# A change to a kernel

A Trainium2 kernel in raw Bass. Each change is traced through the code before it is run; then its result is given, and at the end why.

## The inputs

From the reference program:

~~~python
kernel_name = 'mk_xattn_ffn_d1_seqx_r4_6feb5a'
~~~

The reference program's inputs, by name, type and shape:

~~~text
x: float32 [4, 1024, 256]
ctx_1024: float32 [4, 154, 256]
mask_SxS2_bk0: bool [1024, 154]
L0_xattn_Wq: float32 [256, 256]
L0_xattn_bq: float32 [256]
L0_xattn_Wk: float32 [256, 256]
L0_xattn_bk: float32 [256]
L0_xattn_Wv: float32 [256, 256]
L0_xattn_bv: float32 [256]
L0_ffn_gate_w: float32 [16, 256]
L0_ffn_w_gate: float32 [16, 256, 128]
L0_ffn_w_up: float32 [16, 256, 128]
L0_ffn_w_down: float32 [16, 128, 256]
L0_ffn_sw_gate: float32 [256, 128]
L0_ffn_sw_up: float32 [256, 128]
L0_ffn_sw_down: float32 [128, 256]
~~~

## The kernel

This version passes the check below. Parts that the changes do not touch are left out, as marked.

~~~python
from contextlib import ExitStack
import concourse.bass as bass
from concourse import mybir
ALU = mybir.AluOpType
ACT = mybir.ActivationFunctionType
AX_X = mybir.AxisListType.X
F32 = mybir.dt.float32
F32R = mybir.dt.float32r
U32 = mybir.dt.uint32
U8 = mybir.dt.uint8
P = 128
LN_EPS = 1e-5
NORM_EPS = 1e-12
MASKED = -3e38
HI, LO = 0, 1
PE_AT = dict(scores=(0, .5), attend=(5.5, 6), logits=(12,), turn_z=(12.5,), turn_c=(14.5,))
ACT_AT = dict(exps=(1.5, 2), probs_hi=(5,), t2_hi=(11.5,), read_z=(12.5,), tanh_scores=(13,), combine_rows=(15,))
DVE_AT = dict(maxes=(.5, 1.5), swap_p=(2.5,), sum_reciprocal=(3.5,), probs_lo=(5,), residual=(6, 6.5),
              ln2=(6.5, 7), ln2_scale=(8, 8.5), swap_x2=(8.5,), t2_lo=(11.5,), sum_logits=(13,), top_eight=(13.5,),
# ... lines 20 to 27 stand in the diff
    B, S, D = x.shape
    KEYS = ctx.shape[1]
    E, _, H = w_gate.shape
    TOK = 512
    TILES = TOK // P
    HALF = TOK // 2
    CHUNKS = B * S // TOK
    KD = D // P
    NE = E + 1
    TAIL = KEYS - P
    PAD = 32
    STACK = 3 * PAD
    KROW = P + PAD
    PAIRS = E // 2
    PLACES = 4
    WCOLS = 2 * KD * H + D
# ... lines 44 to 56 left out
    with ExitStack() as stack:
        def sb(name, shape, dt=F32):
            return stack.enter_context(nc.sbuf_tensor(name, shape, dt))
        def sem(name):
            return stack.enter_context(nc.semaphore(name))
# ... lines 62 to 74 left out
        bvb = sb("bvb", [P, D])
        keep = sb("keep", [P, S // P, KEYS])
        minus_half = sb("minus_half", [P, TILES])
        xin = sb("xin", [P, TILES, D])
# ... lines 79 to 117 left out
        wv_in = x2[:, 1, KD:2 * KD, :]
        wq_in = x2[:, 0, KD:2 * KD, :]
        wq_sum = top8[:, 0, 0:2 * KD]
        wqT = hidden[:, 0, 1, :].rearrange("p (m d) -> p m d", m=KD)
        bq_rep = hidden[:, 1, 0, 0:KD * P].rearrange("p (k m) -> p k m", k=KD)
        ctxTt = hidden[:, 1, 1, 0:KD * B * PAD].rearrange("p (k c) -> p k c", k=KD)
        gw_n = zT[0:E, 0:D]
        mask_in = cT[:].bitcast(U8)[:, 0:S // P * KEYS].rearrange("p (t k) -> p t k", k=KEYS)
        def banks(name):
            return stack.enter_context(nc.psum_tensor(name, [P, 2, 512], F32))
        gate_ps, up_ps, y_ps, f_ps = (banks(n) for n in ("gate_ps", "up_ps", "y_ps", "f_ps"))
        (ctx0_loaded, ctx1_loaded, wk_loaded, wq_loaded, wv_loaded, bk_loaded, bq_loaded, gw_loaded, mask_loaded,
         bv_loaded, x_half, x_loaded, stored, c_stored, x_blocked, p_stored, p_moved, t_stored, t_moved) = (
            sem(n) for n in ("ctx0_loaded", "ctx1_loaded", "wk_loaded", "wq_loaded", "wv_loaded", "bk_loaded",
                             "bq_loaded", "gw_loaded", "mask_loaded", "bv_loaded", "x_half", "x_loaded", "stored", "c_stored",
                             "x_blocked", "p_stored", "p_moved", "t_stored", "t_moved"))
# ... lines 134 to 150 stand in the diff
                             "rest_set", "picked", "combined", "c_turned", "c_read", "bn_step", "pool_step", "std_step",
                             "norm_step"))
        (gate_done, up_done, tanh_done, silu_done, prod_done, h_done, h_hi, h_lo, down_done, y_half, y_added) = (
            sem(n) for n in ("gate_done", "up_done", "tanh_done", "silu_done", "prod_done", "h_done",
                             "h_hi", "h_lo", "down_done", "y_half", "y_added"))
        FREE = 2
        POOL_SPLITS = (0, 1, 6, 8, 10, 12, 14, 16)
        EARLY = 5
        def upto(c, per, k):
            return c * per + k
        def due(table, step, at):
            return [part for part, place in enumerate(table[step]) if place == at]
        def slot(c, e):
            return (NE * c + e) % 2
        def nxt(c, e):
            return (c, e) if e < NE else (c + 1, e - NE)
# ... lines 167 to 176 left out
        def _(sp):
# ... lines 178 to 188 left out
            def load_x(c):
                sp.wait_ge(x2_made, upto(c - 1, 2, 2))
                sp.dma_start(xin[:], x_rows[c]).then_inc(x_loaded, 16)
# ... lines 192 to 198 left out
            def store_probs(c):
                sp.wait_ge(p_swapped, c)
# ... lines 201 to 209 left out
            def move_tokens(c):
                sp.wait_ge(x2_swapped, upto(c - 1, KD, KD))
# ... lines 212 to 218 left out
            def spread(c, pair):
                if pair >= PLACES:
                    sp.wait_ge(h_done, upto(c, NE, 2 * (pair - PLACES) + 3 + FREE))
                else:
# ... lines 223 to 225 left out
                    if c == 0 and pair == 0:
                        sp.wait_ge(ctx_turned, 3)
                        sp.wait_ge(gate_scaled, 1)
                        sp.wait_ge(gate_summed, 1)
                    if c == 0 and pair == 1:
                        sp.wait_ge(a_made, 3)
                        sp.wait_ge(brow_made, 2)
                    if c == 0 and pair == 2:
                        sp.wait_ge(v_made, B)
                sp.dma_start(cb[:, pair % PLACES].rearrange("p a t -> p (a t)"),
                             c_rows[2 * pair:2 * pair + 2, :].rearrange("a t -> (a t)").partition_broadcast(P)) \
                    .then_inc(cb_loaded[pair % PLACES], 16)
            def store(c):
                sp.wait_ge(y_added, upto(c, 2, 2 + FREE))
                sp.dma_start(out_rows[c], x2[:, c % 2]).then_inc(stored, 16)
            def store_last():
                for q in range(2):
                    sp.wait_ge(y_added, upto(CHUNKS - 1, 2, q + 1 + FREE))
# ... lines 244 to 250 stand in the diff
                                     vt[b * PAD:(b + 1) * PAD, part, :].bitcast(F32)) \
                            .then_inc(vt_loaded, 16)
            sp.sem_inc(stored, 16 * FREE)
            sp.dma_start(ctx_main[:, 0, :], ctx[0, 0:P, :]).then_inc(ctx0_loaded, 16)
            sp.dma_start(xin[:, 0:2, :], x_rows[0][:, 0:2, :]).then_inc(x_half, 16)
            sp.wait_ge(tail_zeroed, 1)
            for b in range(B):
                sp.dma_start(ctx_tail[PAD * b:PAD * b + TAIL, :], ctx[b, P:KEYS, :]).then_inc(ctx0_loaded, 16)
            sp.dma_start(bk_col[:], bk.rearrange("(k p) -> p k", p=P), allow_slow_non_contiguous=True) \
                .then_inc(bk_loaded, 16)
            sp.dma_start(bq_col[:], bq.rearrange("(k p) -> p k", p=P), allow_slow_non_contiguous=True) \
                .then_inc(bq_loaded, 16)
            sp.dma_start(mask_in[:], mask.rearrange("(t p) k -> p t k", p=P)).then_inc(mask_loaded, 16)
            sp.dma_start(xin[:, 2:4, :], x_rows[0][:, 2:4, :]).then_inc(x_loaded, 16)
            sp.dma_start(ctx_main[:, 1:B, :], ctx[1:B, 0:P, :].rearrange("b p d -> p b d")).then_inc(ctx1_loaded, 16)
            sp.dma_start(wv_in, Wv.rearrange("(k p) e -> p k e", p=P)).then_inc(wv_loaded, 16)
            sp.dma_start(gw_in, gate_w).then_inc(gw_loaded, 16)
            sp.dma_start(bvb[:], bv.partition_broadcast(P)).then_inc(bv_loaded, 16)
# ... lines 269 to 316 left out
        def _(pe):
            mm = nc.tensor.matmul
            turn = nc.tensor.transpose
            def three_pass(ps, pairs, first, last):
                for i, ((lh, ll), (rh, rl)) in enumerate(pairs):
                    mm(ps, lh, rh, start=first and i == 0, stop=False)
                    mm(ps, lh, rl, start=False, stop=False)
                    ins = mm(ps, ll, rh, start=False, stop=last and i == len(pairs) - 1)
# ... lines 325 to 329 left out
            def turn_ctx_first():
                pe.wait_ge(ctx0_loaded, 16 * (1 + B))
                for k in range(KD):
                    turn(y_ps[:, 0, k * P:(k + 1) * P], ctx_main[:, 0, k * P:(k + 1) * P], ident[:])
                for k in range(KD):
                    ins = turn(y_ps[:, 0, (KD + k) * P:(KD + k + 1) * P], ctx_tail[:, k * P:(k + 1) * P], ident[:])
# ... lines 336 to 351 left out
            def keys_first():
                pe.wait_ge(wk_loaded, 16)
                pe.wait_ge(ctxT_read, 2)
                for m in range(KD):
                    for k in range(KD):
                        ins = mm(y_ps[:, 1, m * KEYS:(m + 1) * KEYS], wk_in[:, k, m * P:(m + 1) * P],
                                 ctxT[:, k, 0, 0:KEYS], start=k == 0, stop=k == KD - 1)
                ins.then_inc(kt_made, 1)
            def keys_rest(m):
                if m == 0:
                    pe.wait_ge(ctxT_read, 5)
                else:
                    pe.wait_ge(brow_scaled, 1)
                for k in range(KD):
                    ins = mm((y_ps, up_ps)[m][:, 1, 0:REST].rearrange("p (b c) -> p b c", c=KEYS),
# ... lines 367 to 375 left out
            def keys_by_wq_rest(k):
                if k == 0:
                    pe.wait_ge(a_read, 1)
                else:
                    pe.wait_ge(brow_scaled, 2)
                for m in range(KD):
                    ins = mm((gate_ps, y_ps)[k][:, 1, 0:REST], wqT[:, m, k * P:(k + 1) * P], KT[:, m, KEYS:B * KEYS],
                             start=m == 0, stop=m == KD - 1)
                ins.then_inc(a_made, 1)
            def bias_row_first():
                pe.wait_ge(bq_spread, 1)
                pe.wait_ge(kt_read, 2)
                for m in range(KD):
                    ins = mm(up_ps[:, 1, 0:KEYS], bq_rep[:, m, :], KT[:, m, 0:KEYS], start=m == 0, stop=m == KD - 1)
                ins.then_inc(brow_made, 1)
            def bias_row_rest():
                pe.wait_ge(kt_read, 4)
                for m in range(KD):
                    ins = mm(y_ps[:, 1, 0:REST], bq_rep[:, m, :], KT[:, m, KEYS:B * KEYS], start=m == 0,
                             stop=m == KD - 1)
                ins.then_inc(brow_made, 1)
            def value_tails():
                pe.wait_ge(wv_loaded, 16)
                pe.wait_ge(ctxT_read, 3)
                for k in range(KD):
                    ins = mm(y_ps[:, 0, D:2 * D], ctxTt[:, k, :], wv_in[:, k, :], start=k == 0, stop=k == KD - 1)
                ins.then_inc(vt_made, 1)
# ... lines 403 to 409 stand in the diff
                    pe.wait_ge(c_read, 1)
                for k in range(KD):
                    ins = mm(to, ctxT[:, k, b, 0:P], wv_in[:, k, :], start=k == 0, stop=k == KD - 1)
                ins.then_inc(v_made, 1)
            def turn_router():
                pe.wait_ge(gate_scaled, 1)
                for k in range(KD):
                    ins = turn(up_ps[:, 0, k * E:(k + 1) * E], gw_n[:, k * P:(k + 1) * P], ident[0:E, 0:E])
                ins.then_inc(gate_turned, 1)
            def turn_half(src, turned, q):
                for k in range(KD):
                    for j in js(q):
                        ins = turn(f_ps[:, q, k * HALF + (j % 2) * P:k * HALF + (j % 2 + 1) * P],
                                   src[:, j, k * P:(k + 1) * P], ident[:])
                ins.then_inc(turned, 1)
            def turn_x_first(q):
                pe.wait_ge((x_half, x_loaded)[q], 16)
                turn_half(xin, t1_turned, q)
# ... lines 428 to 430 left out
            def scores(c, q):
                if c == 0:
                    pe.wait_ge(t1_read, q + 1)
                else:
                    pe.wait_ge(x_swapped, c)
# ... lines 436 to 439 left out
                if c == 1:
                    pe.wait_ge(v_lo, B - 1 + q)
# ... lines 442 to 445 left out
                for j in js(q):
                    to = f_ps[:, q, (j % 2) * KEYS:(j % 2 + 1) * KEYS]
                    for k in range(KD):
                        ins = mm(to, xs[:, k, j * P:(j + 1) * P], A[:, c // 2, k, :], start=k == 0, stop=k == KD - 1)
                ins.then_inc(scored, 1)
            def turn_p_first(q):
                pe.wait_ge(exped, 2 * (q + 1))
                pe.wait_ge(pads_set, 1)
                for j in js(q):
                    turn(f_ps[:, q, (j % 2) * P:(j % 2 + 1) * P], att[:, j, 0:P], ident[:])
                for j in js(q):
                    ins = turn(f_ps[0:PAD, q, HALF + (j % 2) * P:HALF + (j % 2 + 1) * P], att[:, j, P:KROW], ident[:])
                ins.then_inc(p_turned, 1)
            def attend(c, q):
                pe.wait_ge(p_hi, of_probs(c, 6, 3, 3 * (q + 1) if c == 0 else 3))
                pe.wait_ge(p_lo, of_probs(c, 4, 2, 2 * (q + 1) if c == 0 else 2))
                if c % 2 == 0:
                    pe.wait_ge(v_hi, c // 2 + 1)
                    pe.wait_ge(v_lo, c // 2 + 1)
                if c == 2:
                    pe.wait_ge(vt_loaded, 16 * 3 * (B - 1))
                par, b = c % 2, c // 2
                for j in js(q):
                    to = f_ps[:, q, (j % 2) * D:(j % 2 + 1) * D]
# ... lines 470 to 474 left out
            def logits(c):
# ... lines 476 to 480 left out
                for k in range(KD):
                    mm(f_ps[0:2 * E, 0, :], G[:, k, :], xT[:, par, HI, k, :], start=k == 0, stop=False)
                for k in range(KD):
                    ins = mm(f_ps[0:E, 0, :], G[:, k, 0:E], xT[:, par, LO, k, :], start=False, stop=k == KD - 1)
                ins.then_inc(routed_z, 1)
            def turn_z(c):
                pe.wait_ge(z_read, upto(c, 1, 1))
                turn(f_ps[:, 0, 0:TILES * 2 * E], zT[:, 0:P], ident[:]).then_inc(z_turned, 1)
            def turn_c(c):
                pe.wait_ge(combined, upto(c, 1, 1))
                turn(f_ps[0:TILES * E, 1, 0:P], cw.rearrange("p j e -> p (j e)"), ident[:]).then_inc(c_turned, 1)
            def first_of(c, e, ps, col, free, done):
# ... lines 493 to 504 left out
                ins = three_pass(ps[:, i, :], [((W[:, e, HI, col + k * H:col + (k + 1) * H],
# ... lines 506 to 515 left out
            def down(c, e):
# ... lines 517 to 519 left out
                if e == 0:
                    pe.wait_ge(y_added, upto(c, 2, FREE))
                    if c == 0:
                        pe.wait_ge(v_lo, 2)
                        pe.wait_ge(a_read, 3)
                for j in range(TILES):
                    t = slice(j * P, (j + 1) * P)
                    ins = three_pass(y_ps[:, j // 2, (j % 2) * D:(j % 2 + 1) * D],
# ... lines 528 to 533 left out
            def front(at, c):
                for part in due(PE_AT, "scores", at):
                    scores(c, part)
                for part in due(PE_AT, "attend", at):
                    attend(c, part)
                if due(PE_AT, "logits", at):
                    logits(c)
                if due(PE_AT, "turn_z", at):
                    turn_z(c)
                if due(PE_AT, "turn_c", at):
# ... lines 544 to 558 left out
            values(0, y_ps[:, 0, 0:D])
# ... lines 560 to 566 left out
            values(1, y_ps[:, 0, 0:D])
# ... lines 568 to 579 left out
            values(2, f_ps[:, 0, 0:D])
            gate(0, 2)
            up(0, 2)
            values(3, f_ps[:, 1, 0:D])
# ... lines 584 to 598 left out
        def _(act):
# ... lines 600 to 603 left out
            def read_ctx_first():
                act.wait_ge(ctx_turned, 1)
                af(ctxT[:, :, 0, 0:P], y_ps[:, 0, 0:D].rearrange("p (k c) -> p k c", k=KD), ACT.Copy) \
                    .then_inc(ctxT_read, 1)
                af(ctxT[:, :, :, P:KROW], y_ps[:, 0, D:2 * D].rearrange("p (k b c) -> p k b c", k=KD, b=B), ACT.Copy) \
                    .then_inc(ctxT_read, 1)
            def read_ctx_tails():
                af(ctxTt, y_ps[:, 0, D:2 * D].rearrange("p (k c) -> p k c", k=KD), ACT.Copy).then_inc(ctxT_read, 1)
# ... lines 612 to 626 left out
            def read_keys_first():
                act.wait_ge(bk_loaded, 16)
                act.wait_ge(kt_made, 1)
                for m in range(KD):
                    af(KT[:, m, 0:KEYS], y_ps[:, 1, m * KEYS:(m + 1) * KEYS], ACT.Identity, bias=bk_col[:, m:m + 1]) \
                        .then_inc(kt_read, 1)
            def read_keys_rest(m):
                act.wait_ge(kt_made, 2 + m)
                af(KT[:, m, KEYS:B * KEYS], (y_ps, up_ps)[m][:, 1, 0:REST], ACT.Identity, bias=bk_col[:, m:m + 1]) \
                    .then_inc(kt_read, 1)
            def read_a_first():
                act.wait_ge(a_made, 1)
                af(A[:, 0, :, :], gate_ps[:, 1, 0:KD * KEYS].rearrange("p (k q) -> p k q", k=KD), ACT.Copy,
                   scale=SCALE).then_inc(a_read, 1)
            def read_a_rest(k):
                act.wait_ge(a_made, 2 + k)
                af(A[:, 1:B, k, :], (gate_ps, y_ps)[k][:, 1, 0:REST].rearrange("p (b q) -> p b q", q=KEYS), ACT.Copy,
                   scale=SCALE).then_inc(a_read, 1)
            def bias_row_first():
                act.wait_ge(brow_made, 1)
                af(brow[:, 0:KEYS], up_ps[:, 1, 0:KEYS], ACT.Copy, scale=SCALE).then_inc(brow_scaled, 1)
            def bias_row_rest():
# ... lines 649 to 662 stand in the diff
                af(gw_n, gw_in, ACT.Square, accum_out=gsq[:, 0:1]).then_inc(gate_summed, 1)
            def router_hi():
                act.wait_ge(gate_turned, 1)
                af(G[:, :, 0:E], up_ps[:, 0, 0:KD * E].rearrange("p (k e) -> p k e", k=KD), ACT.Copy) \
                    .then_inc(gate_split, 1)
            def split_hi(e):
                act.wait_ge(staged[e % STAGES], 48 * (e // STAGES + 1))
                af(W[:, e, HI, :], stage[:, e % STAGES, :], ACT.Copy).then_inc(w_hi, 1)
            def read_t1_first(q):
                act.wait_ge(t1_turned, q + 1)
                af(xs[:, :, q * HALF:(q + 1) * HALF], f_ps[:, q, :].rearrange("p (k t) -> p k t", k=KD), ACT.Copy) \
                    .then_inc(t1_read, 1)
            def t2_hi_first(q):
                act.wait_ge(t2_turned, q + 1)
                af(xT[:, 0, HI, :, q * HALF:(q + 1) * HALF], f_ps[:, q, :].rearrange("p (k t) -> p k t", k=KD),
                   ACT.Copy).then_inc(t2_hi, 1)
# ... lines 679 to 682 left out
            def exps(c, q):
                act.wait_ge(maxed, upto(c, 2, q + 1))
                for j in js(q):
                    af(att[:, j, 0:KEYS], att[:, j, 0:KEYS], ACT.Exp, bias=nmax[:, j:j + 1],
                       accum_out=esum[:, j:j + 1]).then_inc(exped, 1)
            def probs_hi_first(q):
                act.wait_ge(p_turned, q + 1)
                t = slice(q * HALF, (q + 1) * HALF)
                af(xT[:, 0, HI, 0, t], f_ps[:, q, 0:HALF], ACT.Copy).then_inc(p_hi, 1)
                af(ptail[0:PAD, t], f_ps[0:PAD, q, HALF:2 * HALF], ACT.Copy).then_inc(p_hi, 1)
# ... lines 693 to 699 left out
            def read_z(c):
                act.wait_ge(routed_z, upto(c, 1, 1))
                for j in range(TILES):
                    ins = af(zT[j * 2 * E:(j + 1) * 2 * E, 0:P], f_ps[0:2 * E, 0, j * P:(j + 1) * P], ACT.Copy)
# ... lines 704 to 710 left out
            def combine_rows(c):
# ... lines 712 to 716 left out
                af(cT[0:TILES * E, 0:P], f_ps[0:TILES * E, 1, 0:P], ACT.Copy).then_inc(c_read, 1)
# ... lines 718 to 737 left out
            def front(at, c):
                for part in due(ACT_AT, "exps", at):
                    exps(c, part)
                if due(ACT_AT, "probs_hi", at):
                    write_probs_hi(c)
                if due(ACT_AT, "t2_hi", at):
                    write_t2_hi(c)
                if due(ACT_AT, "read_z", at):
                    read_z(c)
                if due(ACT_AT, "tanh_scores", at):
                    tanh_scores(c)
                if due(ACT_AT, "combine_rows", at):
                    combine_rows(c)
            act.sem_inc(h_hi, FREE)
            load_weights()
            read_ctx_first()
            read_t1_first(0)
            read_keys_first()
            write_keep(0, 2)
            write_wqT()
            read_ctx_tails()
            bias_row_first()
            router_norms()
            read_a_first()
            read_t1_first(1)
            write_keep(2, 4)
            read_ctx_rest(0)
            read_ctx_rest(1)
# ... lines 766 to 783 stand in the diff
            read_a_rest(0)
            split_hi(4)
            read_z(0)
            tanh_scores(0)
            tanh_gate(0, 0)
            read_a_rest(1)
            tanh_gate(0, 1)
            combine_rows(0)
            hidden_hi(0, 0)
            write_v_hi(2, f_ps[:, 0, 0:D])
            for c in range(CHUNKS):
                ahead = c + 1 < CHUNKS
                for s in range(NE):
                    if s + 2 < NE or ahead:
                        tanh_gate(c, s + 2)
                    if c == 0 and s == 0:
                        write_v_hi(3, f_ps[:, 1, 0:D])
# ... lines 801 to 808 left out
        @block.vector
        def _(dve):
            V_ = nc.vector
            def spread_bq():
                dve.wait_ge(bq_loaded, 16)
                dve.wait_ge(consts_set, 1)
                for m in range(KD):
                    ins = V_.tensor_scalar(bq_rep[:, m, :], ident[:], 0.0, bq_col[:, m:m + 1], ALU.mult, ALU.add)
                ins.then_inc(bq_spread, 1)
            def write_v_lo(b, ps):
                dve.wait_ge(v_hi, b + 1)
                V_.tensor_tensor(V[:, b, LO, :], ps, V[:, b, HI, :].bitcast(F32), ALU.subtract).then_inc(v_lo, 1)
            def mean_wq():
                dve.wait_ge(wq_turned, 1)
                V_.tensor_reduce(wq_sum[:, 0:KD], gate_ps[:, 0, :].rearrange("p (m d) -> p m d", m=KD), AX_X, ALU.add) \
# ... lines 824 to 834 stand in the diff
                dve.wait_ge(gate_inv, 1)
                V_.tensor_scalar(gw_n, gw_in, gsq[:, 2:3], None, ALU.mult).then_inc(gate_scaled, 1)
            def router_lo():
                dve.wait_ge(gate_split, 1)
                V_.tensor_tensor(G[:, :, E:2 * E], up_ps[:, 0, 0:KD * E].rearrange("p (k e) -> p k e", k=KD),
                                 G[:, :, 0:E].bitcast(F32), ALU.subtract).then_inc(gate_split, 1)
            def add_bias_first(q):
                dve.wait_ge(keep_set, q + 1)
                dve.wait_ge(brow_scaled, 1)
                V_.tensor_tensor(keepb[:, 2 * q:2 * q + 2, :], keep[:, 2 * q:2 * q + 2, :],
                                 brow[:, 0:KEYS].unsqueeze(1).broadcast_to([P, 2, KEYS]), ALU.add) \
                    .then_inc(bias_first, 1)
            def split_lo(e):
                dve.wait_ge(w_hi, e + 1)
                V_.tensor_tensor(W[:, e, LO, :], stage[:, e % STAGES, :], W[:, e, HI, :].bitcast(F32),
                                 ALU.subtract).then_inc(w_lo_dve, 1)
            def ln_stats(src, first, done, c, q):
                for j in js(q):
                    ins = V_.bn_stats(stats[:, j, :], src[:, j, :])
                ins.then_inc(bn_step, 1)
                dve.wait_ge(bn_step, upto(c, 4, q + 1 if first else q + 3))
                for j in js(q):
                    ins = V_.bn_aggr(meanvar[:, j, :], stats[:, j, :])
                ins.then_inc(done, 1)
            def ln_scale(src, rstd_ready, done, c, q):
                dve.wait_ge(rstd_ready, upto(c, 2, q + 1))
                for j in js(q):
                    ins = V_.tensor_scalar(xn[:, j, :], src[:, j, :], meanvar[:, j, 0:1], rstd[:, j:j + 1],
                                           ALU.subtract, ALU.mult)
                ins.then_inc(done, 1)
            def ln1(c, q):
# ... lines 866 to 871 left out
                ln_stats(xin, True, ln1_stats, c, q)
            def swap_x(c):
                dve.wait_ge(x_blocked, upto(c - 1, 64, 64))
                V_.transpose(xs[:].rearrange("p k t -> p (k t)"), blocks[:]).then_inc(x_swapped, 1)
            def swap_p(c):
                dve.wait_ge(exped, upto(c, TILES, TILES))
                V_.transpose(p_blocks, att[:].rearrange("t j (b r) -> t r j b", b=SQ)).then_inc(p_swapped, 1)
            def swap_x2(c):
                dve.wait_ge(ln2_done, upto(c, 2, 2))
                for k in range(KD):
                    V_.transpose(t_blocks[:, :, k], xn[:, :, k * P:(k + 1) * P].rearrange("t j (b r) -> t r j b", b=SQ)) \
                        .then_inc(x2_swapped, 1)
            def t2_lo_first(q):
                dve.wait_ge(t2_hi, q + 1)
                t = slice(q * HALF, (q + 1) * HALF)
                V_.tensor_tensor(xT[:, 0, LO, :, t], f_ps[:, q, :].rearrange("p (k t) -> p k t", k=KD),
                                 xT[:, 0, HI, :, t].bitcast(F32), ALU.subtract).then_inc(t2_lo, 1)
            def write_t2_lo(c):
                for k in range(KD):
                    dve.wait_ge(t2_hi, upto(c, 2, k + 1))
                    V_.tensor_tensor(xT[:, c % 2, LO, k, :], tT[:, k, :], xT[:, c % 2, HI, k, :].bitcast(F32),
                                     ALU.subtract).then_inc(t2_lo, 1)
            def mask_and_max(c, q):
                if c == 0:
                    dve.wait_ge(bias_first, q + 1)
                else:
                    dve.wait_ge(bias_added, c)
                dve.wait_ge(scored, upto(c, 2, q + 1))
                dve.wait_ge(ln1_rstd, upto(c, 2, q + 1))
                if c == 1 and q == 0:
                    dve.wait_ge(p_turned, 2)
                for j in js(q):
                    ins = V_.scalar_tensor_tensor(out=att[:, j, 0:KEYS], in0=f_ps[:, q, (j % 2) * KEYS:(j % 2 + 1) * KEYS],
                                                  scalar=rstd[:, j:j + 1], in1=keepb[:, j, :], op0=ALU.mult, op1=ALU.add)
                ins.then_inc(scaled, 1)
                dve.wait_ge(scaled, upto(c, 2, q + 1))
                V_.tensor_reduce(rsum[:, 2 * q:2 * q + 2], att[:, 2 * q:2 * q + 2, 0:KEYS], AX_X, ALU.max) \
                    .then_inc(maxes, 1)
                dve.wait_ge(maxes, upto(c, 2, q + 1))
                V_.tensor_scalar(nmax[:, 2 * q:2 * q + 2], rsum[:, 2 * q:2 * q + 2], -1.0, None, ALU.mult) \
                    .then_inc(maxed, 1)
            def sum_reciprocal(c):
                dve.wait_ge(exped, upto(c, TILES, TILES))
                dve.wait_ge(maxed, upto(c, 2, 2))
                V_.reciprocal(rsum, esum).then_inc(rsummed, 1)
            def write_probs_lo(c):
                dve.wait_ge(p_hi, of_probs(c, 6, 3, 3))
                V_.tensor_tensor(xT[:, c % 2, LO, 0, :], pT, xT[:, c % 2, HI, 0, :].bitcast(F32), ALU.subtract) \
                    .then_inc(p_lo, 1)
                V_.tensor_tensor(ptail[PAD:2 * PAD, :], pT_tail, ptail[0:PAD, :].bitcast(F32), ALU.subtract) \
                    .then_inc(p_lo, 1)
            def probs_lo_first(q):
                dve.wait_ge(p_hi, 3 * q + 2)
                t = slice(q * HALF, (q + 1) * HALF)
                V_.tensor_tensor(xT[:, 0, LO, 0, t], f_ps[:, q, 0:HALF], xT[:, 0, HI, 0, t].bitcast(F32),
                                 ALU.subtract).then_inc(p_lo, 1)
                V_.tensor_tensor(ptail[PAD:2 * PAD, t], f_ps[0:PAD, q, HALF:2 * HALF],
                                 ptail[0:PAD, t].bitcast(F32), ALU.subtract).then_inc(p_lo, 1)
            def residual(c, q):
                if q == 0:
# ... lines 932 to 938 stand in the diff
                                                  op0=ALU.mult, op1=ALU.add)
                ins.then_inc(x2_made, 1)
            def ln2(c, q):
                dve.wait_ge(x2_made, upto(c, 2, q + 1))
                ln_stats(x2[:, c % 2], False, ln2_stats, c, q)
            def ln2_scale(c, q):
                ln_scale(x2[:, c % 2], ln2_rstd, ln2_done, c, q)
            def sum_logits(c):
                dve.wait_ge(z_turned, upto(c, 1, 1))
                V_.tensor_reduce(z, f_ps[:, 0, 0:TILES * 2 * E].rearrange("p (j t e) -> p j e t", j=TILES, t=2),
                                 AX_X, ALU.add).then_inc(z_summed, 1)
            def top_eight(c):
                dve.wait_ge(tanh_z, upto(c, 1, 1))
                V_.tensor_scalar(score, z, 0.5, 0.5, ALU.mult, ALU.add).then_inc(scores_set, 1)
                dve.wait_ge(scores_set, upto(c, 1, 1))
                for j in range(TILES):
                    ins = V_.max(top8[:, j, :], score[:, j, :])
                ins.then_inc(topped, 1)
                dve.wait_ge(topped, upto(c, 1, 1))
                for j in range(TILES):
                    V_.match_replace(rest[:, j, :], top8[:, j, :], score[:, j, :], 0.0).then_inc(rest_set, 1)
                V_.tensor_reduce(ssum, top8[:], AX_X, ALU.add).then_inc(rest_set, 1)
            def weights(c):
                dve.wait_ge(rest_set, upto(c, TILES + 1, TILES + 1))
                V_.tensor_tensor(cw, score, rest, ALU.subtract).then_inc(picked, 1)
                V_.reciprocal(srec, ssum).then_inc(picked, 1)
                dve.wait_ge(picked, upto(c, 2, 2))
                for j in range(TILES):
                    ins = V_.tensor_scalar(cw[:, j, :], cw[:, j, :], srec[:, j:j + 1], 0.5, ALU.mult, ALU.mult)
                ins.then_inc(combined, 1)
            def silu_up(c, e):
# ... lines 970 to 972 left out
                V_.scalar_tensor_tensor(out=ew[:, i, :], in0=ew[:, i, :], scalar=1.0, in1=gate_ps[:, i, :],
                                        op0=ALU.add, op1=ALU.mult).then_inc(silu_done, 1)
                dve.wait_ge(silu_done, upto(c, NE, e + 1 + FREE))
                dve.wait_ge(up_done, upto(c, NE, e + 1))
                V_.tensor_tensor(ew[:, i, :], ew[:, i, :], up_ps[:, i, :], ALU.mult).then_inc(prod_done, 1)
            def hidden_lo(c, e):
# ... lines 979 to 981 left out
                V_.tensor_tensor(hs[:, i, LO, :], h[:, i, :], hs[:, i, HI, :].bitcast(F32), ALU.subtract) \
                    .then_inc(h_lo, 1)
            def add_y(c):
                for q in range(2):
# ... lines 986 to 990 left out
                    V_.tensor_tensor(v, v, y_ps[:, q, :], ALU.add).then_inc(y_added, 1)
            def front(at, c):
                if due(DVE_AT, "swap_p", at):
                    swap_p(c)
                for part in due(DVE_AT, "maxes", at):
                    mask_and_max(c, part)
                if due(DVE_AT, "sum_reciprocal", at):
                    sum_reciprocal(c)
                if due(DVE_AT, "probs_lo", at):
                    write_probs_lo(c)
                for part in due(DVE_AT, "residual", at):
                    residual(c, part)
                for part in due(DVE_AT, "ln2", at):
                    ln2(c, part)
                for part in due(DVE_AT, "ln2_scale", at):
                    ln2_scale(c, part)
                if due(DVE_AT, "swap_x2", at):
                    swap_x2(c)
                if due(DVE_AT, "t2_lo", at):
                    write_t2_lo(c)
                if due(DVE_AT, "sum_logits", at):
                    sum_logits(c)
                if due(DVE_AT, "top_eight", at):
                    top_eight(c)
                if due(DVE_AT, "weights", at):
                    weights(c)
            def soon(at, c):
                for part in due(DVE_SOON, "ln1", at):
                    ln1(c, part)
                if due(DVE_SOON, "swap_x", at):
                    swap_x(c)
            for s_ in (silu_done, prod_done, h_lo):
                dve.sem_inc(s_, FREE)
            dve.sem_inc(y_added, FREE)
            ln1(0, 0)
            spread_bq()
            mean_wq()
            ln1(0, 1)
            add_bias_first(0)
# ... lines 1030 to 1047 stand in the diff
            t2_lo_first(1)
            split_lo(2)
            sum_logits(0)
            top_eight(0)
# ... lines 1052 to 1062 stand in the diff
                ahead = c + 1 < CHUNKS
                for s in range(NE):
                    if s + 2 < NE or ahead:
                        silu_up(c, s + 2)
                    if c == 0 and s == 0:
                        write_v_lo(3, f_ps[:, 1, 0:D])
                    if ahead:
                        front(s, c + 1)
                    if c + 2 < CHUNKS:
                        soon(s, c + 2)
                    if c == 0 and s + EARLY < NE and s + EARLY not in POOL_SPLITS:
                        split_lo(s + EARLY)
                    if s + 1 < NE or ahead:
                        hidden_lo(c, s + 1)
                    if ahead:
                        front(s + .5, c + 1)
# ... lines 1079 to 1082 left out
        def _(pool):
            pg = nc.gpsimd
            def setup():
                pg.memset(ctx_tail, 0.0).then_inc(tail_zeroed, 1)
                pg.memset(ident[:], 0.0).then_inc(pool_step, 1)
                pg.memset(minus_half[:], -0.5)
                pool.wait_ge(pool_step, 1)
                pg.affine_select(out=ident[:], in_=ident[:], compare_op=ALU.not_equal, fill=1.0, base=0,
                                 pattern=[[-1, P]], channel_multiplier=1).then_inc(consts_set, 1)
                pg.memset(masked[:], MASKED).then_inc(consts_set, 1)
                pg.memset(att[:, :, KEYS:KROW], 0.0).then_inc(pads_set, 1)
            def gate_norm():
                pool.wait_ge(gate_summed, 1)
                pg.tensor_scalar(gsq[:, 1:2], gsq[:, 0:1], 1.0, NORM_EPS ** 2, ALU.mult, ALU.max) \
                    .then_inc(pool_step, 1)
                pool.wait_ge(pool_step, 2)
                pg.tensor_tensor(gsq[:, 2:3], gsq[:, 1:2], minus_half[0:E, 0:1], ALU.pow).then_inc(gate_inv, 1)
            def split_lo(e):
                pool.wait_ge(w_hi, e + 1)
                pg.tensor_tensor(W[:, e, LO, :], stage[:, e % STAGES, :], W[:, e, HI, :].bitcast(F32),
                                 ALU.subtract).then_inc(w_lo_pool, 1)
            def inverse_std(stats_ready, done, first, c, q):
                pool.wait_ge(stats_ready, upto(c, 2, q + 1))
                j = slice(2 * q, 2 * q + 2)
                pg.tensor_scalar(var_eps[:, j], meanvar[:, j, 1], LN_EPS, 1.0, ALU.add, ALU.mult).then_inc(std_step, 1)
                pool.wait_ge(std_step, upto(c, 4, q + 1 if first else q + 3))
                pg.tensor_tensor(rstd[:, j], var_eps[:, j], minus_half[:, j], ALU.pow).then_inc(done, 1)
            def add_bias(c):
                pool.wait_ge(maxes, upto(c - 1, 2, 2))
                if c == 1:
                    pool.wait_ge(keep_set, 3)
                if c == 2:
                    pool.wait_ge(brow_scaled, 2)
# ... lines 1116 to 1128 stand in the diff
                inverse_std(ln2_stats, ln2_rstd, False, c, q)
            def inverse_norm(c):
                pool.wait_ge(ln2_rstd, upto(c, 2, 2))
                pg.tensor_tensor(rsq, rstd, rstd, ALU.mult).then_inc(norm_step, 1)
                pool.wait_ge(norm_step, upto(c, 3, 1))
                pg.tensor_tensor(nsq, rsq, meanvar[:, :, 1], ALU.mult).then_inc(norm_step, 1)
                pool.wait_ge(norm_step, upto(c, 3, 2))
                pg.tensor_scalar(nsq, nsq, 4.0 * D, 4.0 * NORM_EPS ** 2, ALU.mult, ALU.max).then_inc(norm_step, 1)
                pool.wait_ge(norm_step, upto(c, 3, 3))
                if c > 0:
                    pool.wait_ge(tanh_z, upto(c - 1, 1, 1))
                pg.tensor_tensor(inorm, nsq, minus_half[:], ALU.pow).then_inc(inv_norms, 1)
            def weighted(c, e):
                c, e = nxt(c, e)
                i = slot(c, e)
                pool.wait_ge(prod_done, upto(c, NE, e + 1 + FREE))
                pool.wait_ge(h_hi, upto(c, NE, e - 1 + FREE))
                pool.wait_ge(h_lo, upto(c, NE, e - 1 + FREE))
                if e == 0:
                    if c == 0:
                        pool.wait_ge(brow_made, 2)
                    pg.tensor_scalar(h[:, i, :], ew[:, i, :], 0.5, 1.0, ALU.mult, ALU.mult).then_inc(h_done, 1)
                else:
                    if c == 0 and e == 1:
                        pool.wait_ge(vt_made, 1)
                    pair = (e - 1) // 2
                    pool.wait_ge(cb_loaded[pair % PLACES], upto(c, 32, 16 * (pair // PLACES + 1)))
                    pg.tensor_tensor(h[:, i, :], ew[:, i, :], cb[:, pair % PLACES, (e - 1) % 2, :], ALU.mult) \
                        .then_inc(h_done, 1)
            def front(at, c):
                for part in due(POOL_AT, "ln2_std", at):
                    ln2_std(c, part)
                if due(POOL_AT, "inverse_norm", at):
                    inverse_norm(c)
# ... lines 1163 to 1177 stand in the diff
            ln1_std(0, 1)
# ... lines 1179 to 1186 stand in the diff
            add_bias(1)
            weighted(0, 0)
            for c in range(CHUNKS):
                ahead = c + 1 < CHUNKS
                for s in range(NE):
                    if s + 1 < NE or ahead:
                        weighted(c, s + 1)
                    if c == 0 and s + EARLY < NE and s + EARLY in POOL_SPLITS:
                        split_lo(s + EARLY)
                    if ahead:
                        front(s + .5, c + 1)
                    if c == 0:
                        first(s + .5)
                    if c + 2 < CHUNKS:
                        soon(s + .5, c + 2)
_INS = ['x', 'ctx_1024', 'mask_SxS2_bk0', 'L0_xattn_Wq', 'L0_xattn_bq', 'L0_xattn_Wk', 'L0_xattn_bk',
        'L0_xattn_Wv', 'L0_xattn_bv', 'L0_ffn_gate_w', 'L0_ffn_w_gate', 'L0_ffn_w_up', 'L0_ffn_w_down',
        'L0_ffn_sw_gate', 'L0_ffn_sw_up', 'L0_ffn_sw_down']
def kernel(**inputs):
# ... lines 1206 to 1210 left out
    for name in _INS:
        a = _np.ascontiguousarray(inputs[name])
        arrays[f"in_{name}_dram"] = a
        args.append(nc.dram_tensor(f"in_{name}_dram", a.shape, mybir.dt.from_np(a.dtype), kind="ExternalInput").ap())
    out = nc.dram_tensor("out_0_dram", arrays["in_x_dram"].shape, F32, kind="ExternalOutput").ap()
# ... lines 1216 to 1218 left out
~~~

## The check

Each version is built for the chip and then run in the instruction-level simulator with its race detector on. The run must end, and the outputs must be finite and agree with the reference within bounds. A version can fail by a data race, a semaphore race, a deadlock, NaN or inf, wrong values, a read of memory that it has not written, or a refusal by the build. The simulator fills memory that was never written with NaN and refuses most reads of bytes that still belong to an earlier tile. The race detector takes semaphore waits and drains, with what follows from them, as order. Queue order serves between TensorE's matmuls and transposes, except in the row-tile case below; on another engine it does not order a compute instruction's write after an earlier compute instruction's read, whatever the distance. It also counts as data races, when nothing orders them, two engines on one PSUM bank and 32-partition quadrant, reads included; two matmuls from different row tiles of one tiling mode into one bank and quadrant; and two Pool instructions in which different Q7 cores both read or both write the same 16 partitions, the cores being counted from each operand's start partition. A wait on an engine's compute instruction covers its earlier compute instructions. Most reads of SBUF or PSUM bytes last written under another tensor's name are refused, padding included.

## Change 1, to the kernel above

~~~diff
--- before.py
+++ after.py
@@ -20,8 +20,8 @@
               weights=(13.5,))
 POOL_AT = dict(ln2_std=(7.5, 7.5), inverse_norm=(8.5,))
 DVE_SOON = dict(ln1=(10, 10.5), swap_x=(15.5,))
-POOL_SOON = dict(add_bias=(9.5,), ln1_std=(11.5, 11.5), add_bv=(13.5, 14.5))
-POOL_FIRST = dict(ln1_std=(.5, .5), add_bv=(2.5, 4.5))
+POOL_SOON = dict(add_bias=(9.5,), ln1_std=(11.5, 11.5))
+POOL_FIRST = dict(ln1_std=(.5, .5))
 WARM = 20
 def xattn_moe_kernel(nc, x, ctx, mask, Wq, bq, Wk, bk, Wv, bv, gate_w, w_gate, w_up, w_down,
                      sw_gate, sw_up, sw_down, out):
@@ -134,17 +134,17 @@
         cb_loaded = [sem(f"cb_loaded{i}") for i in range(PLACES)]
         staged = [sem(f"staged{i}") for i in range(STAGES)]
         (consts_set, tail_zeroed, ctx_turned, ctxT_read, wq_turned, wq_summed, wq_mean, wqT_read, kt_made, kt_read, a_made, a_read,
-         bq_spread, brow_made, brow_scaled, v_made, v_hi, v_lo, vt_made, vt_split, vt_loaded, gate_summed, gate_inv, gate_scaled,
+         bq_spread, brow_made, brow_scaled, v_made, v_biased, v_hi, v_lo, vt_made, vt0_split, vt_split, vt_loaded, gate_summed, gate_inv, gate_scaled,
          gate_turned, gate_split, keep_set, pads_set, bias_first, w_hi, w_lo_dve, w_lo_pool) = (
             sem(n) for n in ("consts_set", "tail_zeroed", "ctx_turned", "ctxT_read", "wq_turned", "wq_summed", "wq_mean", "wqT_read", "kt_made",
                              "kt_read", "a_made", "a_read", "bq_spread", "brow_made", "brow_scaled", "v_made",
-                             "v_hi", "v_lo", "vt_made", "vt_split", "vt_loaded", "gate_summed", "gate_inv", "gate_scaled", "gate_turned",
+                             "v_biased", "v_hi", "v_lo", "vt_made", "vt0_split", "vt_split", "vt_loaded", "gate_summed", "gate_inv", "gate_scaled", "gate_turned",
                              "gate_split", "keep_set", "pads_set", "bias_first", "w_hi", "w_lo_dve", "w_lo_pool"))
-        (ln1_stats, ln1_rstd, x_swapped, p_swapped, x2_swapped, t1_turned, t1_read, bias_added, x_biased, scored, scaled, maxes, maxed, exped,
+        (ln1_stats, ln1_rstd, x_swapped, p_swapped, x2_swapped, t1_turned, t1_read, bias_added, scored, scaled, maxes, maxed, exped,
          rsummed, p_turned, p_hi, p_lo, attended, x2_made, ln2_stats, ln2_rstd, inv_norms, ln2_done, t2_turned, t2_hi,
          t2_lo, routed_z, z_read, z_turned, z_summed, tanh_z, scores_set, topped, rest_set, picked, combined, c_turned,
          c_read, bn_step, pool_step, std_step, norm_step) = (
-            sem(n) for n in ("ln1_stats", "ln1_rstd", "x_swapped", "p_swapped", "x2_swapped", "t1_turned", "t1_read", "bias_added", "x_biased", "scored",
+            sem(n) for n in ("ln1_stats", "ln1_rstd", "x_swapped", "p_swapped", "x2_swapped", "t1_turned", "t1_read", "bias_added", "scored",
                              "scaled", "maxes", "maxed", "exped", "rsummed", "p_turned", "p_hi", "p_lo", "attended",
                              "x2_made", "ln2_stats", "ln2_rstd", "inv_norms", "ln2_done", "t2_turned", "t2_hi",
                              "t2_lo", "routed_z", "z_read", "z_turned", "z_summed", "tanh_z", "scores_set", "topped",
@@ -244,7 +244,7 @@
                     sp.dma_start(out_rows[CHUNKS - 1, :, 2 * q:2 * q + 2, :], x2[:, 1, 2 * q:2 * q + 2, :]) \
                         .then_inc(stored, 16)
             def move_v_tails():
-                sp.wait_ge(vt_split, 4)
+                sp.wait_ge(vt_split, 2)
                 for row, part in ((0, HI), (PAD, HI), (2 * PAD, LO)):
                     for b in range(1, B):
                         sp.dma_start(Vtail[row:row + PAD, b, :].bitcast(F32),
@@ -403,7 +403,7 @@
             def values(b, to):
                 if b == 1:
                     pe.wait_ge(v_lo, 1)
-                    pe.wait_ge(vt_split, 4)
+                    pe.wait_ge(vt_split, 2)
                 elif b == 2:
                     pe.wait_ge(z_summed, 1)
                 elif b == 3:
@@ -649,14 +649,15 @@
                 act.wait_ge(brow_made, 2)
                 af(brow[:, KEYS:B * KEYS], y_ps[:, 1, 0:REST], ACT.Copy, scale=SCALE).then_inc(brow_scaled, 1)
             def write_v_hi(b, ps):
-                act.wait_ge(v_made, b + 1)
+                act.wait_ge(v_biased, b + 1)
                 af(V[:, b, HI, :], ps, ACT.Copy).then_inc(v_hi, 1)
-            def write_vt_hi():
-                act.wait_ge(vt_made, 1)
-                act.wait_ge(v_made, 1)
+            def vt_hi_first():
+                act.wait_ge(v_biased, 1)
                 for row in (0, PAD):
                     ins = af(Vtail[row:row + PAD, 0, :], y_ps[0:PAD, 0, D:2 * D], ACT.Copy)
-                ins.then_inc(vt_split, 1)
+                ins.then_inc(vt0_split, 1)
+            def write_vt_hi():
+                act.wait_ge(v_lo, 1)
                 af(vt[:, HI, :], y_ps[:, 0, D:2 * D], ACT.Copy).then_inc(vt_split, 1)
             def router_norms():
                 act.wait_ge(gw_loaded, 16)
@@ -766,18 +767,19 @@
             split_hi(0)
             split_hi(1)
             exps(0, 0)
-            write_vt_hi()
+            exps(0, 1)
+            vt_hi_first()
             write_v_hi(0, y_ps[:, 0, 0:D])
-            exps(0, 1)
             probs_hi_first(0)
             probs_hi_first(1)
+            write_vt_hi()
             read_keys_rest(0)
             read_keys_rest(1)
             split_hi(2)
             write_keep(4, 8)
-            write_v_hi(1, y_ps[:, 0, 0:D])
             bias_row_rest()
             router_hi()
+            write_v_hi(1, y_ps[:, 0, 0:D])
             split_hi(3)
             t2_hi_first(0)
             t2_hi_first(1)
@@ -824,11 +826,20 @@
                     .then_inc(wq_summed, 1)
                 dve.wait_ge(wq_summed, 1)
                 V_.tensor_scalar(wq_sum[:, KD:2 * KD], wq_sum[:, 0:KD], -1.0 / D, None, ALU.mult).then_inc(wq_mean, 1)
-            def write_vt_lo():
-                dve.wait_ge(vt_split, 2)
+            def bias_values(b, ps):
+                dve.wait_ge(v_made, b + 1)
+                if b == 0:
+                    dve.wait_ge(bv_loaded, 16)
+                    dve.wait_ge(vt_made, 1)
+                V_.tensor_tensor(ps, ps, bvb[:].unsqueeze(1).broadcast_to([P, ps.shape[1], D]), ALU.add) \
+                    .then_inc(v_biased, 1)
+            def vt_lo_first():
+                dve.wait_ge(vt0_split, 1)
                 dve.wait_ge(v_hi, 1)
                 V_.tensor_tensor(Vtail[2 * PAD:STACK, 0, :], y_ps[0:PAD, 0, D:2 * D], Vtail[0:PAD, 0, :].bitcast(F32),
-                                 ALU.subtract).then_inc(vt_split, 1)
+                                 ALU.subtract).then_inc(vt0_split, 1)
+            def write_vt_lo():
+                dve.wait_ge(vt_split, 1)
                 V_.tensor_tensor(vt[:, LO, :], y_ps[:, 0, D:2 * D], vt[:, HI, :].bitcast(F32), ALU.subtract) \
                     .then_inc(vt_split, 1)
             def router_scaled():
@@ -932,7 +943,6 @@
                     dve.wait_ge(rsummed, upto(c, 1, 1))
                     dve.wait_ge(stored, upto(c, 16, 16))
                 dve.wait_ge(attended, upto(c, 2, q + 1))
-                dve.wait_ge(x_biased, upto(c, 2, q + 1))
                 for j in js(q):
                     ins = V_.scalar_tensor_tensor(out=x2[:, c % 2, j, :], in0=f_ps[:, q, (j % 2) * D:(j % 2 + 1) * D],
                                                   scalar=rsum[:, j:j + 1], in1=xin[:, j, :],
@@ -1030,18 +1040,21 @@
             add_bias_first(1)
             mask_and_max(0, 0)
             mask_and_max(0, 1)
+            bias_values(0, y_ps[:, 0, :].rearrange("p (t d) -> p t d", d=D))
             router_scaled()
-            write_vt_lo()
+            vt_lo_first()
             write_v_lo(0, y_ps[:, 0, 0:D])
             sum_reciprocal(0)
             probs_lo_first(0)
             probs_lo_first(1)
+            write_vt_lo()
             residual(0, 0)
             ln2(0, 0)
             residual(0, 1)
             ln2_scale(0, 0)
             ln2(0, 1)
             ln2_scale(0, 1)
+            bias_values(1, y_ps[:, 0:1, 0:D])
             router_lo()
             write_v_lo(1, y_ps[:, 0, 0:D])
             t2_lo_first(0)
@@ -1052,11 +1065,13 @@
             weights(0)
             silu_up(0, 0)
             silu_up(0, 1)
+            bias_values(2, f_ps[:, 0:1, 0:D])
             hidden_lo(0, 0)
             split_lo(3)
             write_v_lo(2, f_ps[:, 0, 0:D])
             swap_x(1)
             split_lo(4)
+            bias_values(3, f_ps[:, 1:2, 0:D])
             ln1(1, 0)
             ln1(1, 1)
             for c in range(CHUNKS):
@@ -1116,13 +1131,6 @@
                 pg.tensor_tensor(keepb[:], keep[:, (c % 2) * TILES:(c % 2 + 1) * TILES, :],
                                  brow[:, c // 2 * KEYS:(c // 2 + 1) * KEYS].unsqueeze(1)
                                  .broadcast_to([P, TILES, KEYS]), ALU.add).then_inc(bias_added, 1)
-            def add_bv(c, q):
-                if c == 0:
-                    pool.wait_ge(bv_loaded, 16)
-                    pool.wait_ge(t1_turned, q + 1)
-                pool.wait_ge(ln1_stats, upto(c, 2, q + 1))
-                xh = xin[:, 2 * q:2 * q + 2, :]
-                pg.tensor_tensor(xh, xh, bvb[:].unsqueeze(1).broadcast_to([P, 2, D]), ALU.add).then_inc(x_biased, 1)
             def ln1_std(c, q):
                 inverse_std(ln1_stats, ln1_rstd, True, c, q)
             def ln2_std(c, q):
@@ -1163,15 +1171,11 @@
             def first(at):
                 for part in due(POOL_FIRST, "ln1_std", at):
                     ln1_std(1, part)
-                for part in due(POOL_FIRST, "add_bv", at):
-                    add_bv(1, part)
             def soon(at, c):
                 if due(POOL_SOON, "add_bias", at):
                     add_bias(c)
                 for part in due(POOL_SOON, "ln1_std", at):
                     ln1_std(c, part)
-                for part in due(POOL_SOON, "add_bv", at):
-                    add_bv(c, part)
             pool.sem_inc(h_done, FREE)
             setup()
             ln1_std(0, 0)
@@ -1179,8 +1183,6 @@
             gate_norm()
             split_lo(0)
             split_lo(1)
-            add_bv(0, 0)
-            add_bv(0, 1)
             ln2_std(0, 0)
             ln2_std(0, 1)
             inverse_norm(0)
~~~

### Trace

1. Hunks in order.
- Placement tables: `add_bv` leaves `POOL_SOON` and `POOL_FIRST`.
- Semaphores: `x_biased` goes, `v_biased` and `vt0_split` arrive in both the tuple and the name list.
- SP `move_v_tails` and PE `values(1)`: threshold `vt_split` 4 becomes 2.
- ACT: `write_v_hi` waits on `v_biased`. The tail copy is split into `vt_hi_first` (Vtail batch 0) and `write_vt_hi` (vt). `exps(0, 1)` moves ahead, `write_vt_hi` goes after `probs_hi_first(1)`, `write_v_hi(1)` goes after `router_hi`.
- DVE: new `bias_values(b, ps)` on y_ps bank 0 or f_ps bank 0/1, and `write_vt_lo` is split in two. `residual` loses its `x_biased` wait. Four bias calls are placed.
- Pool: `add_bv` and its calls go.

2. Names and counts. The two lists agree in position: `v_made, v_biased, v_hi`, then `vt_made, vt0_split, vt_split`. The bank of semaphores grows by one net. The printed names come to little more than a hundred, with one group (`staged`) sized in a left-out line, against the 256 on the core, of which some are reserved. No printed wait names `x_biased` any more: its only wait was in `residual`.

3. Does the arithmetic still hold? Before, x2 = (P·V)·rsum + (x + bv). Now V carries bv, and rsum is `V_.reciprocal(rsum, esum)`, where esum is the sum of the same exponentials. The weights times rsum sum to one, so bv comes out once. Pad rows of the tails now hold bv rather than 0. Their weights are zero from `pg.memset(att[:, :, KEYS:KROW], 0.0)`, and bv is finite, so they contribute 0. LN1 statistics come from unbiased x, as before.

4. Are all values biased? Batch 0: `y_ps[:, 0, :].rearrange("p (t d) -> p t d", d=D)` covers both halves of the bank, [P, 2, D]: values(0) in 0:D and all tails in D:2D, with D = 256 since the half-bank layout fills 512. The tail matmul has B*PAD columns of ctxTt, so every batch's tail is in those partitions. Batches 1, 2 and 3 bias only 0:D of their bank. For batch 1, D:2D is not biased a second time. Each batch gets bv once.

5. Operand rules. `tensor_tensor` on Vector has one PSUM input, `ps`, one SBUF input, bvb, and an fp32 PSUM output. The Trainium skill's PSUM page allows one PSUM tensor input and 4-byte writes. Shapes for b = 1: [P, 1, D] against `broadcast_to([P, 1, D])`. bvb is its own tensor, written by the `bv_loaded` DMA, and b = 0 waits `bv_loaded` 16. Later calls follow it.

6. Bank y_ps 0, first use. PE: tails increment vt_made to 1, values(0) increments v_made to 1. DVE waits both, writes, v_biased = 1. ACT `vt_hi_first` waits v_biased 1, reads, vt0_split = 1; `write_v_hi(0)` reads, v_hi = 1. DVE `vt_lo_first` waits vt0_split 1 and v_hi 1, so both ACT reads are over; it raises vt0_split to 2, then `write_v_lo(0)` gives v_lo = 1. ACT `write_vt_hi` waits v_lo 1, which covers both DVE reads; vt_split = 1. DVE `write_vt_lo` waits 1 and gives 2. There is no moment with ACT and DVE together in the bank. DVE's read of its own bias result is ordered through v_biased, ACT and v_hi, not by queue order.

7. Can different increments meet the split thresholds? DVE's increment of each comes only after it has waited for 1, so 1 is always ACT's. vt_split 2 means ACT plus DVE, after which `move_v_tails` reads vt complete, both HI and LO. Threshold 2 matches the new count exactly.

8. Who protects Vtail batch 0 for attend(0), with vt0_split 2 waited by nobody? PE waits `v_hi` 1 and `v_lo` 1. On ACT the Vtail copies precede `write_v_hi(0)`; on DVE the LO rows precede `write_v_lo(0)`. A wait on an engine's compute instruction covers its earlier compute instructions, so the tail is there.

9. values(1) waits v_lo 1 and vt_split 2, so its overwrite follows all four readers. v_made = 2, DVE biases, v_biased = 2, ACT reads, v_hi = 2, DVE subtracts, v_lo = 2. `down(0, 0)` waits v_lo 2 before touching y_ps.

10. f_ps bank 0: values(2) waits z_summed 1, hence `sum_logits` has read. v_made 3, bias, v_biased 3, ACT, v_hi 3, v_lo 3. scores(1, 0) waits `v_lo` B - 1 + 0 = 3. Bank 1: values(3) waits c_read 1; c_read follows combined, which follows the DVE read in `t2_lo_first(1)`. Bias, then v_hi 4, v_lo 4; scores(1, 1) waits 4. The new DVE writes are ordered after earlier reads via PE in each case.

11. Deadlock around b = 2 and 3. DVE waits v_made 3 after `weights(0)` and both silu_up calls, so combined, silu_done and prod_done for slots 0 and 1 are already given. ACT reaches combine_rows and hidden_hi(0, 0) without v_biased 3. v_made 4 needs `gate(0, 2)`, `up(0, 2)` and c_read. Those need slot 0 free (silu_up(0, 0) done), expert 2 split (`split_lo(2)` is earlier) and combine_rows. None is behind bias_values(3) on DVE, and ACT takes write_v_hi(3) only in the loop.

12. Deadlock around b = 0 and 1. `exps(0, 1)` needs maxed 2, and mask_and_max(0, 1) precedes bias_values(0) on DVE, so no cycle. ACT `write_vt_hi` now stands behind `probs_hi_first(1)`, which waits p_turned 2. If PE had values(1) ahead of turn_p_first, it would wait for vt_split 2 for ever. The PE lines between values(0) and values(1) are left out. Seven lines fit there, and twelve before values(2); the remaining first-chunk PE tasks (two turn_p, two keys_rest, two attend, turn_router, and the later ones) fill about that number. The old ACT order also had write_v_hi(1) well after the probabilities. Printed lines show no cycle. With values(1) on either side of attend, vt_split 2 needs only probs_lo_first, not attend.

13. Moved `write_v_hi(1)`: v_biased 2 needs DVE through ln2_scale(0, 1), which needs attended and ln2_rstd; ACT has finished what those need. `router_lo` follows bias_values(1) on DVE and needs only router_hi, which ACT now issues before write_v_hi(1). No circle.

14. What did the removed x_biased wait also order? xin: DVE saw the load before ln1. load_x(1) overwrites xin after x2_made 2; this follows attended from PE, issued after its turns of xin, and DVE's own stats. meanvar: Pool's ln1 read is covered by `ln1_rstd` in mask_and_max, before ln_stats rewrites it. rstd: Pool's ln2 write waits ln2_stats, after DVE's scaled reads. bn_step and std_step counts did not involve add_bv.

15. x2[:, 1] shares bytes with wv_in; residual(1) writes it after attended for chunk 1, on PE behind values(3). Still ordered.

16. Weighing. The riskiest new access is the DVE read-modify-write of y_ps bank 0, closed by `act.wait_ge(v_biased, 1)` and, for the return, `act.wait_ge(v_lo, 1)`. The residual risk is the unseen PE and SP order in step 12. The forecast is that it passes.

Verdict before the run: it passes the check (chance of passing: 87 in 100).

### Result

The version passed the check. It also gave the right result on a Trainium2 chip.

## Why change 1 passed

A near version failed with a data race:

~~~text
PsumBankConflict: PSUM bank conflict (core 0): Activation READ(y_ps) and the earlier DVE READ(y_ps) both use PSUM bank 4, partitions 0-31, and nothing orders them: the earlier instruction is DVE instruction #26 and engine Activation is only synchronized with DVE instructions through #23.
Prior Instruction I-6135 : DVE TensorTensor wait:S[v_hi]>=1 out=[dt.float32r@V_set+256:[[2048, 128], [1, 256]]] in=[dt.float32@y_ps_set:[[1024, 128], [1, 256]], dt.float32@V_set:[[2048, 128], [1, 256]]] op=AluOpType.subtract  update:S[v_lo]++1
[cut]
~~~

From that version to this one:

~~~diff
--- before.py
+++ after.py
@@ -658,4 +658,5 @@
                 ins.then_inc(vt0_split, 1)
             def write_vt_hi():
+                act.wait_ge(v_lo, 1)
                 af(vt[:, HI, :], y_ps[:, 0, D:2 * D], ACT.Copy).then_inc(vt_split, 1)
             def router_norms():
~~~

The delicate place is y_ps bank 0 once values and tails are biased together. ACT and DVE read it in turn. `vt_hi_first` and `write_v_hi(0)` on ACT follow `v_biased`; `vt_lo_first` and `write_v_lo(0)` on DVE follow `dve.wait_ge(vt0_split, 1)` and `dve.wait_ge(v_hi, 1)`. ACT then returns with `write_vt_hi`, and the line that holds it is `act.wait_ge(v_lo, 1)`. DVE returns last, behind `dve.wait_ge(vt_split, 1)`.

The near version lacks only that ACT wait. Its message pairs an ACT read of y_ps with a DVE subtract that waits `v_hi` 1 and raises `v_lo`: that is `write_v_lo(0)`. The ACT instruction itself is not printed; it is likely the copy in `write_vt_hi`. ACT knew DVE only through #23, likely `bias_values(0)`, and the subtract is #26. The two reads take different columns, 0:D and D:2D, yet share bank 4, partitions 0-31.

The rule that two engines on one bank and quadrant conflict, reads included, is in the message and in the Trainium skill's PSUM page, which reports the same for ScalarE and VectorE reads on trn2. The bias itself is sound: each batch gets bv once, and the reciprocal of the exponential sum normalises it. The near version on a chip: not run.

The trace in hindsight. Step 6 decided it: it found the ACT return to the bank and closed it with the `v_lo` wait, which the near run confirms. Step 9 is false in "all four readers": six functions read y_ps bank 0 between `bias_values(0)` and values(1), namely `vt_hi_first`, `write_v_hi(0)`, `write_vt_hi`, `vt_lo_first`, `write_v_lo(0)` and `write_vt_lo`, seven instructions in all. The two waits it names still cover them. Step 12 rested on left-out PE lines and a guess from their number; the pass settles that this order does not deadlock. The chip run separately gave the right result, which supports the bias argument of step 3.

To carry over. When a change lets two engines take turns reading one PSUM bank, check every handover, read after read and disjoint columns included, for a wait that covers, directly or through another engine, the other engine's last access to that bank and quadrant.
